# A change to a kernel

A Trainium2 kernel in raw Bass. Each change is traced through the code before it is run; then its result is given, and at the end why.

## The inputs

From the reference program:

~~~python
kernel_name = 'mk_macaron_d1_jaxref_r8_8792a2'
~~~

The reference program's inputs, by name, type and shape:

~~~text
L0_attn_hidden_states: float32 [8, 512, 128]
L0_attn_attention_mask: int32 [4, 512]
L0_attn_Wk: float32 [128, 128]
L0_attn_bk: float32 [128]
L0_attn_Wka: float32 [128, 128]
L0_attn_bka: float32 [128]
L0_attn_Wv: float32 [128, 128]
L0_attn_bv: float32 [128]
L0_attn_gamma: float32 [128]
L0_attn_beta: float32 [128]
L0_ffn_W_fc: float32 [512, 128]
L0_ffn_W_proj: float32 [128, 512]
~~~

## The kernel

This version passes the check below. Parts that the changes do not touch are left out, as marked.

~~~python
import math
from contextlib import ExitStack
import numpy as np
import concourse.bass as bass
from concourse import mybir
P = 128
F32 = mybir.dt.float32
F32R = mybir.dt.float32r
BF16 = mybir.dt.bfloat16
U8, U16, I32, FP8 = mybir.dt.uint8, mybir.dt.uint16, mybir.dt.int32, mybir.dt.float8e4
I32 = mybir.dt.int32
ALU = mybir.AluOpType
ACT = mybir.ActivationFunctionType
AXIS = mybir.AxisListType
LN_EPS = 1e-5
SPIKE_DECAY, SPIKE_THRESHOLD, SPIKE_STEPS = 0.9, 1.0, 5
FF_JOBS = [("first", b) for b in range(7)] + \
          [("second", 0)] + \
          [("first", 7)] + \
          [("second", b) for b in range(1, 8)]
ATT_STEP = [3, 4, 5, 7, 8, 9, 10, 11]
CONTRACT_ORDER = (0, 1, 2, 3)
DVE_SQUARES = [(0,), ()]
LAST_DVE_SQUARES = (1,)
POOL_SQUARES = [(0,), ()]
SIGN_ADDS = [4, 0]
POOL_SIGN_ADDS = [0, 2]
FP8_STEP = 2.0**-9
ATT_SETS = 3
class FeedForward:
    def __init__(self, i):
        self.layer, self.batch = FF_JOBS[i]
        self.index, self.lane, self.turn = i, i % 2, i // 2
        self.dve_squares = DVE_SQUARES[i in ATT_STEP] if i < len(FF_JOBS) - 2 else LAST_DVE_SQUARES
        self.pool_squares = [c for c in POOL_SQUARES[i in ATT_STEP] if c not in self.dve_squares]
        self.act_squares = [c for c in CONTRACT_ORDER if c not in self.dve_squares and c not in self.pool_squares]
        self.sign_adds = SIGN_ADDS[i in ATT_STEP]
        self.pool_sign_adds = POOL_SIGN_ADDS[i in ATT_STEP]
    def before(self, amount):
        return sum(amount(FeedForward(k)) for k in range(self.lane, self.index, 2))
def feed_forward(i):
    return [FeedForward(i)] if 0 <= i < len(FF_JOBS) else []
def attention(i):
    return [ATT_STEP.index(i)] if i in ATT_STEP else []
# ... lines 45 to 52 left out
def spike_levels():
    levels = []
    for k in range(1, SPIKE_STEPS + 1):
        low, high = (int(np.float32(v).view(np.uint32)) for v in (0.1, 2.0))
        while high - low > 1:
            mid = (low + high) // 2
            if spike_count(np.uint32(mid).view(np.float32)) >= k:
                high = mid
            else:
                low = mid
        levels.append(np.uint32(low).view(np.float32))
    return levels
def sign_form(level):
    ulp = 2.0 ** (int(np.floor(np.log2(level))) - 23)
    middle2 = 2 * int(float(level) / ulp) + 1
    for k in range(1, 4096):
        scale = 2**23 + k
        product = scale * middle2
        bias = float(np.float32(product * ulp * 2.0**-24))
        off = abs(int(bias / ulp * 2.0**24) - product)
        if off < 2**21:
            return scale * 2.0**-23, -bias
    raise ValueError("no scale separates the two")
# ... lines 76 to 80 left out
    half, middle = reach, 1.0
    for _ in range(50):
        middle = (1 + middle**2 * half**2 - half**4 / 8) ** 0.25
# ... lines 84 to 91 left out
    log_scale = -math.log(2) * 2.0**-23
    log_bias = math.log(2) * (127 - mu) + math.log(middle)
    return log_scale, log_bias, root, centre, c0 - centre**2
def macaron_kernel(nc, x, wk, bk, wka, bka, wv, bv, gamma, beta, w_fc, w_proj, out):
    NB, S, D = x.shape
    NT = S // P
    FF = w_fc.shape[0]
    NC = FF // P
    HALF = S // 2
    assert D == P and S == 512 and FF == 512
    assert sorted(FF_JOBS) == sorted((l, b) for l in ("first", "second") for b in range(NB))
    for b in range(NB):
        assert FF_JOBS.index(("first", b)) + 3 <= ATT_STEP[b] <= FF_JOBS.index(("second", b)) - 3
    KEY_SCALE = float(1.0 / np.sqrt(np.float32(D)))
    LEVELS = [sign_form(level) for level in spike_levels()]
    NL = len(LEVELS)
    LOG_SCALE, LOG_BIAS, ROOT, CENTRE, REST = inverse_form()
    RESIDUAL_STEP = 0.5 / SPIKE_STEPS
    WARM_UP, WARM_UP_TURN, WARM_UP_FIRST = 14, 8, 10
    STEPS = len(FF_JOBS) + 3
    FIRST_STEP = -3
    EPS_OF = {0: LN_EPS, 1: LN_EPS, "att": LN_EPS * LN_EPS / (1.0 + LN_EPS)}
    ATT_GAMMA_SCALE = 1.0 / math.sqrt(1.0 + LN_EPS)
    with ExitStack() as ctx:
        def sb(name, shape, dtype=F32):
            return ctx.enter_context(nc.sbuf_tensor(name, shape, dtype))
        def sem(name):
            return ctx.enter_context(nc.semaphore(name))
        def bank(name):
            return ctx.enter_context(nc.psum_tensor(name, [P, 512], F32))
        LANES = (0, 1)
        KINDS = (0, 1, "att")
        hidden = [bank(f"hidden{c}") for c in range(NC)]
        count_bank = hidden[NC - 1]
        work = [bank(f"work{l}") for l in LANES]
        att_work, att_value = bank("att_work"), bank("att_value")
        ident = sb("ident", [P, P])
        ident16 = sb("ident16", [P, P], BF16)
        ones = sb("ones", [P, S])
        minus_half = sb("minus_half", [P, NT])
# ... lines 132 to 137 left out
        proj_t = sb("proj_t", [P, NC, P])
# ... lines 139 to 144 left out
        x_of = {k: [sb(f"x_{k}_{b}", [P, NT, P]) for b in range(NB)] for k in ("first", "att", "second", "out")}
        NEXT = {"first": "att", "second": "out"}
# ... lines 147 to 155 left out
        square = [sb(f"square{l}", [P, NC, S]) for l in LANES]
        signs = [sb(f"signs{l}", [P, NL, S], U8) for l in LANES]
        sign_sum = [sb(f"sign_sum{l}", [P, S], U8) for l in LANES]
# ... lines 159 to 180 left out
        fc_hi_made, fc_ready, proj_ready = sem("fc_hi_made"), sem("fc_ready"), sem("proj_ready")
# ... lines 182 to 184 left out
        out_stored = sem("out_stored")
        def sems(name, kinds):
            return {k: sem(f"{name}_{k}") for k in kinds}
# ... lines 188 to 195 left out
        signs_made = sems("signs_made", LANES)
        sign_sum_made, pool_sum_made = sems("sign_sum_made", LANES), sems("pool_sum_made", LANES)
        x_made = sems("x_made", ("att", "second", "out"))
        key_mm, value_mm, att_mm = sem("key_mm"), sem("value_mm"), sem("att_mm")
        weight_made, sum_made, guess_made = sem("weight_made"), sem("sum_made"), sem("guess_made")
        weight_key_made, guess_sum_made = sem("weight_key_made"), sem("guess_sum_made")
        guess_share_made, off_square_made = sem("guess_share_made"), sem("off_square_made")
        near_share_made, share_key_made = sem("near_share_made"), sem("share_key_made")
        guess_consts_made = sem("guess_consts_made")
        pooled_made, attended_made, attended_turned = sem("pooled_made"), sem("attended_made"), sem("attended_turned")
        def flat(tile):
            return tile[:].rearrange("p t d -> p (t d)")
        def wait_relu(engine, j, c):
            engine.wait_ge(relu_made[j.lane], NC * j.turn + c + 1)
        def wait_dve_square(engine, j, c):
            engine.wait_ge(squares_dve[j.lane], j.before(lambda k: len(k.dve_squares)) + j.dve_squares.index(c) + 1)
        x_tiles = x.rearrange("b (t p) d -> b p t d", p=P)
        out_tiles = out.rearrange("b (t p) d -> b p t d", p=P)
        block = ctx.enter_context(nc.Block())
        @block.sync
        def _(sp):
            sp.dma_start(x_of["first"][0][:], x_tiles[0]).then_inc(x_loaded[0], 16)
            sp.dma_start(proj_raw[:], w_proj.rearrange("d (c f) -> d c f", f=P)).then_inc(proj_loaded, 16)
            sp.dma_start(x_of["first"][1][:], x_tiles[1]).then_inc(x_loaded[1], 16)
            for k, w in enumerate((wk, wv, wka)):
                sp.dma_start(att_raw[:, k, :], w).then_inc(att_loaded, 16)
            sp.dma_start(x_of["first"][2][:], x_tiles[2]).then_inc(x_loaded[2], 16)
            for k, v in enumerate((bk, bv, bka, gamma, beta)):
                sp.dma_start(vectors[:, k:k + 1], v.rearrange("(p a) -> p a", a=1)).then_inc(vectors_loaded, 16)
            for b in range(3, NB):
                sp.dma_start(x_of["first"][b][:], x_tiles[b]).then_inc(x_loaded[b], 16)
            for b in range(NB):
                sp.wait_ge(x_made["out"], b + 1)
                sp.dma_start(out_tiles[b], x_of["out"][b][:]).then_inc(out_stored, 16)
            sp.wait_ge(out_stored, 16 * NB)
        @block.gpsimd
        def _(pool):
            nc.gpsimd.memset(ident[:], 0.0).then_inc(zeros_made, 1)
# ... lines 234 to 249 left out
            def ff_normalise(j):
                normalise(j.lane, j.turn, x_of[j.layer][j.batch], by_dve=j.index == 0)
            def att_normalise(b):
                normalise("att", b, x_of["att"][b])
            def ff_squares(j):
                for c in j.pool_squares:
                    wait_relu(pool, j, c)
                    nc.gpsimd.tensor_tensor(square[j.lane][:, c, :], relu[j.lane][:, c, :], relu[j.lane][:, c, :],
                                            ALU.mult).then_inc(squares_pool[j.lane], 1)
            def ff_pool_sum(j, k):
                if k <= j.pool_sign_adds:
                    pool.wait_ge(signs_made[j.lane], NL * j.turn + k + 1)
                    so_far = signs[j.lane][:, 0, :]
                    if k > 1:
                        so_far = sign_sum[j.lane][:]
                        pool.wait_ge(pool_sum_made[j.lane], j.before(lambda other: other.pool_sign_adds) + k - 1)
                    elif j.turn:
                        pool.wait_ge(count_made[j.lane], j.turn)
                    nc.gpsimd.tensor_tensor(sign_sum[j.lane][:].bitcast(I32), so_far.bitcast(I32),
                                            signs[j.lane][:, k, :].bitcast(I32),
                                            ALU.add).then_inc(pool_sum_made[j.lane], 1)
            def att_guess_sum(b):
                pool.wait_ge(guess_made, b + 1)
                if b >= 2:
                    pool.wait_ge(share_key_made, b - 1)
                nc.gpsimd.tensor_tensor(guess_sum[b % 2][:], weight_sum[b % ATT_SETS][:], guess[b % 2][:],
                                        ALU.mult).then_inc(guess_sum_made, 1)
            def att_guess_share(b):
                pool.wait_ge(weight_key_made, b + 1)
                if b >= 2:
                    pool.wait_ge(near_share_made, b - 1)
                nc.gpsimd.tensor_tensor(guess_share[b % 2][:], weight_key[b % 2][:], guess[b % 2][:],
                                        ALU.mult).then_inc(guess_share_made, 1)
            for i in range(FIRST_STEP, STEPS):
                for j in feed_forward(i - 1):
                    ff_pool_sum(j, 1)
                for b in attention(i - 1):
                    att_guess_share(b)
                for j in feed_forward(i - 1):
                    ff_pool_sum(j, 2)
                for b in attention(i + 1):
                    att_normalise(b)
                for j in feed_forward(i + 2):
                    ff_normalise(j)
                for b in attention(i):
                    att_guess_sum(b)
                for j in feed_forward(i + 1):
                    ff_squares(j)
        @block.scalar
        def _(act):
            act.dma_start(fc_raw[:], w_fc.rearrange("(c p) d -> p c d", p=P)).then_inc(fc_loaded, 16)
# ... lines 301 to 303 left out
            def ff_relu(j, c):
                act.wait_ge(hidden_made[j.lane], NC * j.turn + c + 1)
                nc.scalar.activation(relu[j.lane][:, c, :], hidden[c][:], ACT.Relu).then_inc(relu_made[j.lane], 1)
            def ff_square(j, c):
                if c in j.act_squares:
                    wait_relu(act, j, c)
                    nc.scalar.activation(square[j.lane][:, c, :], relu[j.lane][:, c, :],
                                         ACT.Square).then_inc(squares_act[j.lane], 1)
            def ff_sign(j, k):
                if k == 0:
                    act.wait_ge(y_made[j.lane], j.turn + 1)
                if k == 0 and j.turn:
                    act.wait_ge(count_made[j.lane], j.turn)
                scale, bias = LEVELS[k]
                nc.scalar.activation(signs[j.lane][:, k, :], work[j.lane][:], ACT.Sign, bias=bias,
                                     scale=scale).then_inc(signs_made[j.lane], 1)
            def att_part_hi(b):
                act.wait_ge(turned["att"], b + 1)
                if b >= ATT_SETS:
                    act.wait_ge(value_mm, b - ATT_SETS + 1)
                nc.scalar.activation(att_hi[b % ATT_SETS][:], att_work[:], ACT.Copy).then_inc(hi_made["att"], 1)
# ... lines 325 to 333 left out
            def att_guess(b):
                act.wait_ge(sum_made, b + 1)
                if b == 0:
                    act.wait_ge(guess_consts_made, 2)
                if b >= 2:
                    act.wait_ge(guess_share_made, b - 1)
                nc.scalar.activation(guess[b % 2][:], weight_sum[b % ATT_SETS][:].bitcast(I32), ACT.Exp,
                                     bias=log_bias[:, 0:1], scale=LOG_SCALE).then_inc(guess_made, 1)
            def att_off_square(b):
                act.wait_ge(guess_sum_made, b + 1)
                if b >= 2:
                    act.wait_ge(near_share_made, b - 1)
                nc.scalar.activation(off_square[b % 2][:], guess_sum[b % 2][:], ACT.Square,
                                     bias=off_centre[:, 0:1]).then_inc(off_square_made, 1)
# ... lines 348 to 351 left out
            for i in range(FIRST_STEP, STEPS):
                for b in attention(i - 1):
                    att_guess(b)
                for j in feed_forward(i - 1):
                    ff_sign(j, 0)
                for b in attention(i):
                    att_part_hi(b)
                for j in feed_forward(i - 1):
                    ff_sign(j, 1)
                for j in feed_forward(i):
                    ff_relu(j, 0)
                for j in feed_forward(i - 1):
                    ff_sign(j, 2)
                for j in feed_forward(i):
                    ff_relu(j, 1)
                    ff_square(j, 0)
                for j in feed_forward(i - 1):
                    ff_sign(j, 3)
                for j in feed_forward(i):
                    ff_square(j, 1)
                for b in attention(i):
                    att_weight(b)
                for b in attention(i - 1):
                    att_off_square(b)
                for j in feed_forward(i):
                    ff_relu(j, 2)
                for j in feed_forward(i - 1):
                    ff_sign(j, 4)
                for j in feed_forward(i):
# ... lines 381 to 386 left out
        def _(dve):
# ... lines 388 to 408 left out
            def att_layer_norm(b):
                dve.wait_ge(x_made["att"], b + 1)
                layer_norm("att", b, x_of["att"][b])
            def first_normalise(j):
                dve.wait_ge(rstd_made[j.lane], 1)
                for t in range(NT):
                    nc.vector.tensor_scalar(normed[j.lane][:, t, :], x_of[j.layer][j.batch][:, t, :],
                                            neg_mean[j.lane][:, t:t + 1], rstd[j.lane][:, t:t + 1], ALU.add,
                                            ALU.mult).then_inc(normed_made[j.lane], 1)
            def ff_lo(j):
                dve.wait_ge(hi_made[j.lane], j.turn + 1)
                nc.vector.tensor_tensor(in_lo[j.lane][:], work[j.lane][:], in_hi[j.lane][:].bitcast(F32),
                                        ALU.subtract).then_inc(lo_made[j.lane], 1)
            def att_part_lo(b):
                dve.wait_ge(hi_made["att"], b + 1)
                nc.vector.tensor_tensor(att_lo[b % ATT_SETS][:], att_work[:], att_hi[b % ATT_SETS][:].bitcast(F32),
                                        ALU.subtract).then_inc(lo_made["att"], 1)
            def ff_dve_square(j, c):
                if c in j.dve_squares:
                    wait_relu(dve, j, c)
                    nc.vector.tensor_tensor(square[j.lane][:, c, :], relu[j.lane][:, c, :], relu[j.lane][:, c, :],
                                            ALU.mult).then_inc(squares_dve[j.lane], 1)
            def ff_sum_sign(j, k):
                if k <= j.sign_adds:
                    dve.wait_ge(signs_made[j.lane], NL * j.turn + k + 1)
                    so_far = signs[j.lane][:, 0, :]
                    if k > 1:
                        so_far = sign_sum[j.lane][:]
                        dve.wait_ge(sign_sum_made[j.lane], j.before(lambda other: other.sign_adds) + k - 1)
                    nc.vector.tensor_tensor(sign_sum[j.lane][:].bitcast(U16), so_far.bitcast(U16),
                                            signs[j.lane][:, k, :].bitcast(U16), ALU.add).then_inc(sign_sum_made[j.lane], 1)
            def ff_add(j):
                dve.wait_ge(count_made[j.lane], j.turn + 1)
                nc.vector.scalar_tensor_tensor(
                    flat(x_of[NEXT[j.layer]][j.batch]), count_bank[:], RESIDUAL_STEP / FP8_STEP,
                    flat(x_of[j.layer][j.batch]), ALU.mult, ALU.add).then_inc(x_made[NEXT[j.layer]], 1)
            def att_sum(b):
                dve.wait_ge(weight_made, b + 1)
                nc.vector.tensor_tensor_scan(weight_sum[b % ATT_SETS][:], ones[:], weight[b % ATT_SETS][:], 0.0,
                                             ALU.mult, ALU.add).then_inc(sum_made, 1)
            def att_weight_key(b):
                dve.wait_ge(key_mm, b + 1)
                if b >= 2:
                    dve.wait_ge(guess_share_made, b - 1)
                nc.vector.scalar_tensor_tensor(weight_key[b % 2][:], att_work[:], kv_bias[:, 0:1],
                                               weight[b % ATT_SETS][:], ALU.add,
                                               ALU.mult).then_inc(weight_key_made, 1)
            def att_near_share(b):
                dve.wait_ge(off_square_made, b + 1)
                dve.wait_ge(guess_share_made, b + 1)
                if b:
                    dve.wait_ge(share_key_made, b)
                nc.vector.scalar_tensor_tensor(near_share[:], off_square[b % 2][:], REST, guess_share[b % 2][:],
                                               ALU.add, ALU.mult).then_inc(near_share_made, 1)
            def att_share_key(b):
                dve.wait_ge(near_share_made, b + 1)
                if b:
                    dve.wait_ge(pooled_made, b)
                nc.vector.scalar_tensor_tensor(share_key[:], guess_sum[b % 2][:], ROOT, near_share[:],
                                               ALU.subtract, ALU.mult).then_inc(share_key_made, 1)
            def att_pool(b):
                dve.wait_ge(share_key_made, b + 1)
                nc.vector.tensor_tensor_scan(pooled[:], ones[:], share_key[:], 0.0, ALU.mult,
                                             ALU.subtract).then_inc(pooled_made, 1)
            def att_product(b):
                dve.wait_ge(pooled_made, b + 1)
                dve.wait_ge(value_mm, b + 1)
                if b:
                    dve.wait_ge(attended_turned, b)
                nc.vector.scalar_tensor_tensor(attended[:], att_value[:], kv_bias[:, 1:2], pooled[:],
                                               ALU.add, ALU.mult).then_inc(attended_made, 1)
            def att_add(b):
                dve.wait_ge(attended_turned, b + 1)
                nc.vector.tensor_tensor(flat(x_of["second"][b]), att_value[:], flat(x_of["att"][b]), ALU.add).then_inc(x_made["second"], 1)
            def fc_split_ident():
                dve.wait_ge(ident_made, 1)
                nc.vector.tensor_copy(ident16[:], ident[:]).then_inc(ident16_made, 1)
            def fc_low_part():
                dve.wait_ge(fc_hi_made, 1)
                nc.vector.tensor_tensor(flat(fc_lo), hidden[2][:], flat(fc_hi).bitcast(F32),
                                        ALU.subtract).then_inc(fc_ready, 1)
# ... lines 490 to 514 left out
            nc.vector.memset(off_centre[:], -CENTRE).then_inc(guess_consts_made, 1)
            nc.vector.memset(log_bias[:], LOG_BIAS).then_inc(guess_consts_made, 1)
            for i in range(FIRST_STEP, STEPS):
                for j in feed_forward(i - 2):
                    ff_sum_sign(j, 1)
                    ff_sum_sign(j, 2)
                for b in attention(i - 3):
                    att_add(b)
                for j in feed_forward(i):
                    if j.index == 0:
                        ff_lo(j)
                for j in feed_forward(i + 1):
                    ff_layer_norm(j)
                    if j.index == 0:
                        fc_split_ident()
                        first_normalise(j)
                for b in attention(i - 1):
                    att_sum(b)
                for b in attention(i - 2):
                    att_near_share(b)
                for b in attention(i - 1):
                    att_weight_key(b)
                for j in feed_forward(i - 2):
                    ff_sum_sign(j, 3)
                    ff_sum_sign(j, 4)
                for b in attention(i - 2):
                    att_share_key(b)
                for j in feed_forward(i):
                    if j.index > 0:
                        ff_lo(j)
                for b in attention(i - 2):
                    att_pool(b)
                for j in feed_forward(i - 2):
                    ff_add(j)
                for b in attention(i - 2):
                    att_product(b)
                for b in attention(i):
                    att_part_lo(b)
                for j in feed_forward(i):
                    ff_dve_square(j, 1)
                    ff_dve_square(j, 0)
                for b in attention(i + 1):
                    att_layer_norm(b)
                if i == -1:
                    fc_low_part()
                if i == 0:
                    attention_weights()
# ... lines 562 to 566 left out
        def _(pe):
            def product(dst, w_hi, w_lo, x_hi, x_lo, wait_lo=None):
                nc.tensor.matmul(dst, w_lo, x_hi, start=True, stop=False)
                nc.tensor.matmul(dst, w_hi, x_hi, start=False, stop=False)
                if wait_lo:
                    pe.wait_ge(*wait_lo)
                return nc.tensor.matmul(dst, w_hi, x_lo, start=False, stop=True)
            def ff_turn(j):
                if j.turn:
                    pe.wait_ge(signs_made[j.lane], NL * j.turn)
                for t in range(NT):
                    pe.wait_ge(normed_made[j.lane], NT * j.turn + t + 1)
                    last = nc.tensor.transpose(work[j.lane][:, t * P:(t + 1) * P], normed[j.lane][:, t, :], ident[:])
                last.then_inc(turned[j.lane], 1)
            def ff_expand(j, c):
                if c == 0:
                    pe.wait_ge(hi_made[j.lane], j.turn + 1)
                for last in feed_forward(j.index - 1):
                    wait_relu(pe, last, c)
                if hidden[c] is count_bank:
                    for last in feed_forward(j.index - 2):
                        pe.wait_ge(x_made[NEXT[last.layer]], last.batch + 1)
                product(hidden[c][:], fc_hi[:, c, :], fc_lo[:, c, :], in_hi[j.lane][:],
                        in_lo[j.lane][:], (lo_made[j.lane], j.turn + 1) if c == 0 else None
                        ).then_inc(hidden_made[j.lane], 1)
            def ff_contract(j, c):
                if j.index == 0:
                    pe.wait_ge(proj_ready, 1)
                if c in j.dve_squares:
                    wait_dve_square(pe, j, c)
                elif c in j.act_squares:
                    made = j.before(lambda k: len(k.act_squares)) + j.act_squares.index(c) + 1
                    pe.wait_ge(squares_act[j.lane], made)
                else:
                    made = j.before(lambda k: len(k.pool_squares)) + j.pool_squares.index(c) + 1
                    pe.wait_ge(squares_pool[j.lane], made)
                mm = nc.tensor.matmul(work[j.lane][:], proj_t[:, c, :], square[j.lane][:, c, :],
                                      start=(c == CONTRACT_ORDER[0]), stop=(c == CONTRACT_ORDER[-1]))
                if c == CONTRACT_ORDER[-1]:
                    mm.then_inc(y_made[j.lane], 1)
            def ff_count(j):
                adds = j.sign_adds + j.pool_sign_adds
                addends = [sign_sum[j.lane][:]] + [signs[j.lane][:, k, :] for k in range(adds + 1, NL)]
                if j.sign_adds:
                    pe.wait_ge(sign_sum_made[j.lane], j.before(lambda other: other.sign_adds) + j.sign_adds)
                else:
                    made = j.before(lambda other: other.pool_sign_adds) + j.pool_sign_adds
                    pe.wait_ge(pool_sum_made[j.lane], made)
                if adds < NL - 1:
                    pe.wait_ge(signs_made[j.lane], NL * (j.turn + 1))
                for last in feed_forward(j.index + 1) or [j]:
                    wait_relu(pe, last, NC - 1)
                for t in range(NT):
                    tokens = slice(t * P, (t + 1) * P)
                    for k, addend in enumerate(addends):
                        last = nc.tensor.matmul(count_bank[:, tokens], addend[:, tokens].bitcast(FP8), ident16[:],
                                                start=(k == 0), stop=(k == len(addends) - 1))
                last.then_inc(count_made[j.lane], 1)
# ... lines 625 to 634 left out
            def att_key_attention(b):
                pe.wait_ge(lo_made["att"], b + 1)
                att_mm_of(b, 2, att_work[:]).then_inc(att_mm, 1)
            def att_keys(b):
                pe.wait_ge(weight_made, b + 1)
                att_mm_of(b, 0, att_work[:]).then_inc(key_mm, 1)
            def att_values(b):
                if b:
                    pe.wait_ge(x_made["second"], b)
                att_mm_of(b, 1, att_value[:]).then_inc(value_mm, 1)
            def att_turn_back(b):
                pe.wait_ge(attended_made, b + 1)
                for t in range(NT):
                    last = nc.tensor.transpose(att_value[:, t * P:(t + 1) * P], attended[:, t * P:(t + 1) * P], ident[:])
                last.then_inc(attended_turned, 1)
# ... lines 650 to 662 left out
            for i in range(FIRST_STEP, STEPS):
                for j in feed_forward(i):
                    ff_turn(j)
                for j in feed_forward(i - 1):
                    ff_contract(j, 2)
                    ff_contract(j, 3)
                for b in attention(i):
                    att_turn(b)
                for j in feed_forward(i - 2):
                    ff_count(j)
                if i == 0:
                    for _ in range(WARM_UP_FIRST):
                        nc.tensor.transpose(hidden[0][:, 0:P], ident[:], ident[:])
                    pe.wait_ge(fc_ready, 1)
                for j in feed_forward(i):
                    ff_expand(j, 0)
                    ff_expand(j, 1)
                if i == 0:
                    pe.wait_ge(ident16_made, 1)
                    pe.wait_ge(att_loaded, 16 * 3)
                    for a in range(3):
# ... lines 684 to 698 left out
                for j in feed_forward(i):
                    ff_expand(j, 2)
                    ff_expand(j, 3)
                for b in attention(i - 2):
                    att_turn_back(b)
                for b in attention(i):
                    att_key_attention(b)
                for j in feed_forward(i):
                    ff_contract(j, 0)
                    ff_contract(j, 1)
                for b in attention(i):
                    att_keys(b)
                for b in attention(i - 1):
                    att_values(b)
_INS = ["L0_attn_hidden_states", "L0_attn_Wk", "L0_attn_bk", "L0_attn_Wka", "L0_attn_bka", "L0_attn_Wv",
        "L0_attn_bv", "L0_attn_gamma", "L0_attn_beta", "L0_ffn_W_fc", "L0_ffn_W_proj"]
def kernel(**inputs):
# ... lines 716 to 721 left out
    for name in _INS:
        a = _np.ascontiguousarray(inputs[name])
        arrays[f"in_{name}_dram"] = a
        args.append(nc.dram_tensor(f"in_{name}_dram", a.shape, _mybir.dt.from_np(a.dtype), kind="ExternalInput").ap())
    shape = inputs["L0_attn_hidden_states"].shape
    out = nc.dram_tensor("out_0_dram", shape, _mybir.dt.float32, kind="ExternalOutput").ap()
# ... lines 728 to 731 left out
~~~

## The check

Each version is built for the chip and then run in the instruction-level simulator with its race detector on. The run must end, and the outputs must be finite and agree with the reference within bounds. A version can fail by a data race, a semaphore race, a deadlock, NaN or inf, wrong values, a read of memory that it has not written, or a refusal by the build. The simulator fills memory that was never written with NaN and refuses most reads of bytes that still belong to an earlier tile.

## Change 1, to the kernel above

~~~diff
--- before.py
+++ after.py
@@ -21,9 +21,10 @@
 ATT_STEP = [3, 4, 5, 7, 8, 9, 10, 11]
 CONTRACT_ORDER = (0, 1, 2, 3)
 DVE_SQUARES = [(0,), ()]
-LAST_DVE_SQUARES = (1,)
+NEXT_TO_LAST_DVE_SQUARES = (1,)
+LAST_SQUARES = {"pool": (0,), "dve": (1, 2), "act": (3,)}
 POOL_SQUARES = [(0,), ()]
-SIGN_ADDS = [4, 0]
+SIGN_ADDS = [4, 2]
 POOL_SIGN_ADDS = [0, 2]
 FP8_STEP = 2.0**-9
 ATT_SETS = 3
@@ -31,11 +32,18 @@
     def __init__(self, i):
         self.layer, self.batch = FF_JOBS[i]
         self.index, self.lane, self.turn = i, i % 2, i // 2
-        self.dve_squares = DVE_SQUARES[i in ATT_STEP] if i < len(FF_JOBS) - 2 else LAST_DVE_SQUARES
+        self.dve_squares = DVE_SQUARES[i in ATT_STEP] if i < len(FF_JOBS) - 2 else NEXT_TO_LAST_DVE_SQUARES
         self.pool_squares = [c for c in POOL_SQUARES[i in ATT_STEP] if c not in self.dve_squares]
         self.act_squares = [c for c in CONTRACT_ORDER if c not in self.dve_squares and c not in self.pool_squares]
         self.sign_adds = SIGN_ADDS[i in ATT_STEP]
         self.pool_sign_adds = POOL_SIGN_ADDS[i in ATT_STEP]
+        self.is_last = i == len(FF_JOBS) - 1
+        if self.is_last:
+            self.pool_squares, self.dve_squares, self.act_squares = (LAST_SQUARES[e] for e in ("pool", "dve", "act"))
+        self.by_pairs = i >= len(FF_JOBS) - 2
+        self.sign_parts = 5
+        if self.by_pairs:
+            self.sign_parts, self.sign_adds, self.pool_sign_adds = 3, 2, 0
     def before(self, amount):
         return sum(amount(FeedForward(k)) for k in range(self.lane, self.index, 2))
 def feed_forward(i):
@@ -92,6 +100,21 @@
     log_scale = -math.log(2) * 2.0**-23
     log_bias = math.log(2) * (127 - mu) + math.log(middle)
     return log_scale, log_bias, root, centre, c0 - centre**2
+def pair_form(low, high):
+    def after(value):
+        return np.uint32(int(value.view(np.uint32)) + 1).view(np.float32)
+    def stepped(scale, value, bias):
+        return np.float32(float(scale) * float(value) + float(bias))
+    near = int(np.float32(1 / (float(high) - float(low))).view(np.uint32))
+    for off in sorted(range(-64, 65), key=abs):
+        scale = np.uint32(near + off).view(np.float32)
+        middle = np.float32(0.5 - float(scale) * (float(low) + float(after(low))) / 2)
+        for ulps in range(-3, 4):
+            bias = np.uint32(int(middle.view(np.uint32)) + ulps).view(np.float32)
+            if (stepped(scale, low, bias) <= 0.5 < stepped(scale, after(low), bias)
+                    and stepped(scale, high, bias) < 1.5 <= stepped(scale, after(high), bias)):
+                return float(scale), float(bias)
+    raise ValueError("no scale meets both levels")
 def macaron_kernel(nc, x, wk, bk, wka, bka, wv, bv, gamma, beta, w_fc, w_proj, out):
     NB, S, D = x.shape
     NT = S // P
@@ -103,8 +126,11 @@
     for b in range(NB):
         assert FF_JOBS.index(("first", b)) + 3 <= ATT_STEP[b] <= FF_JOBS.index(("second", b)) - 3
     KEY_SCALE = float(1.0 / np.sqrt(np.float32(D)))
-    LEVELS = [sign_form(level) for level in spike_levels()]
+    SPIKE_LEVELS = spike_levels()
+    LEVELS = [sign_form(level) for level in SPIKE_LEVELS]
     NL = len(LEVELS)
+    STAIRS = [(ACT.Relu, pair_form(*SPIKE_LEVELS[0:2])), (ACT.Sign, LEVELS[4]),
+              (ACT.Relu, pair_form(*SPIKE_LEVELS[2:4]))]
     LOG_SCALE, LOG_BIAS, ROOT, CENTRE, REST = inverse_form()
     RESIDUAL_STEP = 0.5 / SPIKE_STEPS
     WARM_UP, WARM_UP_TURN, WARM_UP_FIRST = 14, 8, 10
@@ -125,6 +151,8 @@
         count_bank = hidden[NC - 1]
         work = [bank(f"work{l}") for l in LANES]
         att_work, att_value = bank("att_work"), bank("att_value")
+        last_lane = (len(FF_JOBS) - 1) % 2
+        y_tiles = [work[last_lane], att_work, att_value, hidden[0]]
         ident = sb("ident", [P, P])
         ident16 = sb("ident16", [P, P], BF16)
         ones = sb("ones", [P, S])
@@ -196,6 +224,8 @@
         signs_made = sems("signs_made", LANES)
         sign_sum_made, pool_sum_made = sems("sign_sum_made", LANES), sems("pool_sum_made", LANES)
         x_made = sems("x_made", ("att", "second", "out"))
+        y_tile_made, sign_tile_made = sem("y_tile_made"), sem("sign_tile_made")
+        first_pair_added, sum_tile_made, x_tile_made = sem("first_pair_added"), sem("sum_tile_made"), sem("x_tile_made")
         key_mm, value_mm, att_mm = sem("key_mm"), sem("value_mm"), sem("att_mm")
         weight_made, sum_made, guess_made = sem("weight_made"), sem("sum_made"), sem("guess_made")
         weight_key_made, guess_sum_made = sem("weight_key_made"), sem("guess_sum_made")
@@ -224,10 +254,13 @@
                 sp.dma_start(vectors[:, k:k + 1], v.rearrange("(p a) -> p a", a=1)).then_inc(vectors_loaded, 16)
             for b in range(3, NB):
                 sp.dma_start(x_of["first"][b][:], x_tiles[b]).then_inc(x_loaded[b], 16)
-            for b in range(NB):
+            for b in range(NB - 1):
                 sp.wait_ge(x_made["out"], b + 1)
                 sp.dma_start(out_tiles[b], x_of["out"][b][:]).then_inc(out_stored, 16)
-            sp.wait_ge(out_stored, 16 * NB)
+            for t in range(NT):
+                sp.wait_ge(x_tile_made, t + 1)
+                sp.dma_start(out_tiles[NB - 1][:, t, :], x_of["out"][NB - 1][:, t, :]).then_inc(out_stored, 16)
+            sp.wait_ge(out_stored, 16 * (NB - 1 + NT))
         @block.gpsimd
         def _(pool):
             nc.gpsimd.memset(ident[:], 0.0).then_inc(zeros_made, 1)
@@ -258,7 +291,7 @@
                                             ALU.mult).then_inc(squares_pool[j.lane], 1)
             def ff_pool_sum(j, k):
                 if k <= j.pool_sign_adds:
-                    pool.wait_ge(signs_made[j.lane], NL * j.turn + k + 1)
+                    pool.wait_ge(signs_made[j.lane], j.before(lambda other: other.sign_parts) + k + 1)
                     so_far = signs[j.lane][:, 0, :]
                     if k > 1:
                         so_far = sign_sum[j.lane][:]
@@ -283,8 +316,8 @@
             for i in range(FIRST_STEP, STEPS):
                 for j in feed_forward(i - 1):
                     ff_pool_sum(j, 1)
-                for b in attention(i - 1):
-                    att_guess_share(b)
+                for j in feed_forward(i):
+                    ff_squares(j)
                 for j in feed_forward(i - 1):
                     ff_pool_sum(j, 2)
                 for b in attention(i + 1):
@@ -292,9 +325,8 @@
                 for j in feed_forward(i + 2):
                     ff_normalise(j)
                 for b in attention(i):
+                    att_guess_share(b)
                     att_guess_sum(b)
-                for j in feed_forward(i + 1):
-                    ff_squares(j)
         @block.scalar
         def _(act):
             act.dma_start(fc_raw[:], w_fc.rearrange("(c p) d -> p c d", p=P)).then_inc(fc_loaded, 16)
@@ -309,13 +341,26 @@
                     wait_relu(act, j, c)
                     nc.scalar.activation(square[j.lane][:, c, :], relu[j.lane][:, c, :],
                                          ACT.Square).then_inc(squares_act[j.lane], 1)
+            def last_signs():
+                for t in range(NT):
+                    tokens = slice(t * P, (t + 1) * P)
+                    act.wait_ge(y_tile_made, t + 1)
+                    for k, (func, (scale, bias)) in enumerate(STAIRS):
+                        nc.scalar.activation(signs[last_lane][:, k, tokens], y_tiles[t][:, 0:P], func, bias=bias,
+                                             scale=scale).then_inc(sign_tile_made, 1)
             def ff_sign(j, k):
+                if j.is_last:
+                    if k == 0:
+                        last_signs()
+                    return
                 if k == 0:
                     act.wait_ge(y_made[j.lane], j.turn + 1)
                 if k == 0 and j.turn:
                     act.wait_ge(count_made[j.lane], j.turn)
-                scale, bias = LEVELS[k]
-                nc.scalar.activation(signs[j.lane][:, k, :], work[j.lane][:], ACT.Sign, bias=bias,
+                if k >= j.sign_parts:
+                    return
+                func, (scale, bias) = STAIRS[k] if j.by_pairs else (ACT.Sign, LEVELS[k])
+                nc.scalar.activation(signs[j.lane][:, k, :], work[j.lane][:], func, bias=bias,
                                      scale=scale).then_inc(signs_made[j.lane], 1)
             def att_part_hi(b):
                 act.wait_ge(turned["att"], b + 1)
@@ -352,28 +397,26 @@
             for i in range(FIRST_STEP, STEPS):
                 for b in attention(i - 1):
                     att_guess(b)
-                for j in feed_forward(i - 1):
-                    ff_sign(j, 0)
                 for b in attention(i):
                     att_part_hi(b)
                 for j in feed_forward(i - 1):
+                    ff_sign(j, 0)
                     ff_sign(j, 1)
                 for j in feed_forward(i):
                     ff_relu(j, 0)
                 for j in feed_forward(i - 1):
                     ff_sign(j, 2)
                 for j in feed_forward(i):
+                    ff_square(j, 0)
                     ff_relu(j, 1)
-                    ff_square(j, 0)
-                for j in feed_forward(i - 1):
-                    ff_sign(j, 3)
-                for j in feed_forward(i):
-                    ff_square(j, 1)
                 for b in attention(i):
                     att_weight(b)
+                for j in feed_forward(i - 1):
+                    ff_sign(j, 3)
                 for b in attention(i - 1):
                     att_off_square(b)
                 for j in feed_forward(i):
+                    ff_square(j, 1)
                     ff_relu(j, 2)
                 for j in feed_forward(i - 1):
                     ff_sign(j, 4)
@@ -428,16 +471,66 @@
                     wait_relu(dve, j, c)
                     nc.vector.tensor_tensor(square[j.lane][:, c, :], relu[j.lane][:, c, :], relu[j.lane][:, c, :],
                                             ALU.mult).then_inc(squares_dve[j.lane], 1)
+            def ff_sum_pairs(j, k):
+                if k > j.sign_adds:
+                    return
+                made = j.before(lambda other: other.sign_adds) + k - 1
+                dve.wait_ge(signs_made[j.lane], j.before(lambda other: other.sign_parts) + k + 1)
+                so_far = signs[j.lane][:, 1, :]
+                if k > 1:
+                    so_far = sign_sum[j.lane][:]
+                    dve.wait_ge(sign_sum_made[j.lane], made)
+                nc.vector.scalar_tensor_tensor(sign_sum[j.lane][:], signs[j.lane][:, 2 * (k - 1), :], 2.0, so_far,
+                                               ALU.min, ALU.add).then_inc(sign_sum_made[j.lane], 1)
+            def last_first_pair(j, t):
+                tokens = slice(t * P, (t + 1) * P)
+                dve.wait_ge(sign_tile_made, 3 * t + 2)
+                nc.vector.scalar_tensor_tensor(sign_sum[j.lane][:, tokens], signs[j.lane][:, 0, tokens], 2.0,
+                                               signs[j.lane][:, 1, tokens], ALU.min,
+                                               ALU.add).then_inc(first_pair_added, 1)
+            def last_second_pair(j, t):
+                tokens = slice(t * P, (t + 1) * P)
+                dve.wait_ge(sign_tile_made, 3 * t + 3)
+                dve.wait_ge(first_pair_added, t + 1)
+                nc.vector.scalar_tensor_tensor(sign_sum[j.lane][:, tokens], signs[j.lane][:, 2, tokens], 2.0,
+                                               sign_sum[j.lane][:, tokens], ALU.min,
+                                               ALU.add).then_inc(sum_tile_made, 1)
+            def last_add(j, t):
+                tokens = slice(t * P, (t + 1) * P)
+                dve.wait_ge(sum_tile_made, t + 1)
+                nc.vector.scalar_tensor_tensor(x_of["out"][j.batch][:, t, :], sign_sum[j.lane][:, tokens],
+                                               RESIDUAL_STEP, x_of["second"][j.batch][:, t, :], ALU.mult,
+                                               ALU.add).then_inc(x_tile_made, 1)
+            def last_tiles(j):
+                for t in range(NT):
+                    last_first_pair(j, t)
+                    if t:
+                        last_add(j, t - 1)
+                    last_second_pair(j, t)
+                last_add(j, NT - 1)
             def ff_sum_sign(j, k):
-                if k <= j.sign_adds:
-                    dve.wait_ge(signs_made[j.lane], NL * j.turn + k + 1)
+                if j.is_last:
+                    if k == 1:
+                        last_tiles(j)
+                    return
+                if j.by_pairs:
+                    ff_sum_pairs(j, k)
+                    return
+                n = k - j.pool_sign_adds
+                if 1 <= n <= j.sign_adds:
+                    dve.wait_ge(signs_made[j.lane], j.before(lambda other: other.sign_parts) + k + 1)
                     so_far = signs[j.lane][:, 0, :]
                     if k > 1:
                         so_far = sign_sum[j.lane][:]
-                        dve.wait_ge(sign_sum_made[j.lane], j.before(lambda other: other.sign_adds) + k - 1)
+                    if n > 1:
+                        dve.wait_ge(sign_sum_made[j.lane], j.before(lambda other: other.sign_adds) + n - 1)
+                    elif j.pool_sign_adds:
+                        dve.wait_ge(pool_sum_made[j.lane], j.before(lambda other: other.pool_sign_adds) + k - 1)
                     nc.vector.tensor_tensor(sign_sum[j.lane][:].bitcast(U16), so_far.bitcast(U16),
                                             signs[j.lane][:, k, :].bitcast(U16), ALU.add).then_inc(sign_sum_made[j.lane], 1)
             def ff_add(j):
+                if j.is_last:
+                    return
                 dve.wait_ge(count_made[j.lane], j.turn + 1)
                 nc.vector.scalar_tensor_tensor(
                     flat(x_of[NEXT[j.layer]][j.batch]), count_bank[:], RESIDUAL_STEP / FP8_STEP,
@@ -515,11 +608,6 @@
             nc.vector.memset(off_centre[:], -CENTRE).then_inc(guess_consts_made, 1)
             nc.vector.memset(log_bias[:], LOG_BIAS).then_inc(guess_consts_made, 1)
             for i in range(FIRST_STEP, STEPS):
-                for j in feed_forward(i - 2):
-                    ff_sum_sign(j, 1)
-                    ff_sum_sign(j, 2)
-                for b in attention(i - 3):
-                    att_add(b)
                 for j in feed_forward(i):
                     if j.index == 0:
                         ff_lo(j)
@@ -528,33 +616,46 @@
                     if j.index == 0:
                         fc_split_ident()
                         first_normalise(j)
+                for j in feed_forward(i - 2):
+                    ff_sum_sign(j, 1)
                 for b in attention(i - 1):
                     att_sum(b)
+                for j in feed_forward(i - 2):
+                    ff_sum_sign(j, 2)
+                for j in feed_forward(i - 1):
+                    if j.is_last:
+                        ff_dve_square(j, 1)
+                        ff_dve_square(j, 2)
                 for b in attention(i - 2):
                     att_near_share(b)
+                for j in feed_forward(i - 2):
+                    ff_sum_sign(j, 3)
+                for b in attention(i - 2):
+                    att_share_key(b)
                 for b in attention(i - 1):
                     att_weight_key(b)
                 for j in feed_forward(i - 2):
-                    ff_sum_sign(j, 3)
                     ff_sum_sign(j, 4)
                 for b in attention(i - 2):
-                    att_share_key(b)
+                    att_pool(b)
                 for j in feed_forward(i):
                     if j.index > 0:
                         ff_lo(j)
-                for b in attention(i - 2):
-                    att_pool(b)
-                for j in feed_forward(i - 2):
-                    ff_add(j)
                 for b in attention(i - 2):
                     att_product(b)
                 for b in attention(i):
                     att_part_lo(b)
-                for j in feed_forward(i):
-                    ff_dve_square(j, 1)
-                    ff_dve_square(j, 0)
+                for j in feed_forward(i - 2):
+                    ff_add(j)
                 for b in attention(i + 1):
                     att_layer_norm(b)
+                for b in attention(i - 2):
+                    att_add(b)
+                for j in feed_forward(i):
+                    ff_dve_square(j, 0)
+                for j in feed_forward(i):
+                    if not j.is_last:
+                        ff_dve_square(j, 1)
                 if i == -1:
                     fc_low_part()
                 if i == 0:
@@ -573,7 +674,7 @@
                 return nc.tensor.matmul(dst, w_hi, x_lo, start=False, stop=True)
             def ff_turn(j):
                 if j.turn:
-                    pe.wait_ge(signs_made[j.lane], NL * j.turn)
+                    pe.wait_ge(signs_made[j.lane], j.before(lambda other: other.sign_parts))
                 for t in range(NT):
                     pe.wait_ge(normed_made[j.lane], NT * j.turn + t + 1)
                     last = nc.tensor.transpose(work[j.lane][:, t * P:(t + 1) * P], normed[j.lane][:, t, :], ident[:])
@@ -589,9 +690,7 @@
                 product(hidden[c][:], fc_hi[:, c, :], fc_lo[:, c, :], in_hi[j.lane][:],
                         in_lo[j.lane][:], (lo_made[j.lane], j.turn + 1) if c == 0 else None
                         ).then_inc(hidden_made[j.lane], 1)
-            def ff_contract(j, c):
-                if j.index == 0:
-                    pe.wait_ge(proj_ready, 1)
+            def wait_square(j, c):
                 if c in j.dve_squares:
                     wait_dve_square(pe, j, c)
                 elif c in j.act_squares:
@@ -600,21 +699,50 @@
                 else:
                     made = j.before(lambda k: len(k.pool_squares)) + j.pool_squares.index(c) + 1
                     pe.wait_ge(squares_pool[j.lane], made)
+            def ff_contract(j, c):
+                if j.index == 0:
+                    pe.wait_ge(proj_ready, 1)
+                if j.is_last:
+                    if c == 0:
+                        wait_square(j, 0)
+                        for t in range(NT):
+                            last_contract(j, t, 0)
+                    return
+                wait_square(j, c)
                 mm = nc.tensor.matmul(work[j.lane][:], proj_t[:, c, :], square[j.lane][:, c, :],
                                       start=(c == CONTRACT_ORDER[0]), stop=(c == CONTRACT_ORDER[-1]))
                 if c == CONTRACT_ORDER[-1]:
                     mm.then_inc(y_made[j.lane], 1)
+            def last_contract(j, t, c):
+                if c == 0 and y_tiles[t] is att_work:
+                    pe.wait_ge(weight_key_made, NB)
+                if c == 0 and y_tiles[t] is att_value:
+                    pe.wait_ge(x_made["second"], NB)
+                mm = nc.tensor.matmul(y_tiles[t][:, 0:P], square[j.lane][:, c, t * P:(t + 1) * P], proj_t[:, c, :],
+                                      start=(c == 0), stop=(c == NC - 1))
+                if c == NC - 1:
+                    mm.then_inc(y_tile_made, 1)
+            def last_contract_tiles(j):
+                order = [(0, 1), (1, 1), (0, 2), (0, 3), (1, 2), (1, 3), (2, 1), (2, 2), (2, 3), (3, 1), (3, 2), (3, 3)]
+                waited = set()
+                for t, c in order:
+                    if c not in waited:
+                        wait_square(j, c)
+                        waited.add(c)
+                    last_contract(j, t, c)
             def ff_count(j):
-                adds = j.sign_adds + j.pool_sign_adds
-                addends = [sign_sum[j.lane][:]] + [signs[j.lane][:, k, :] for k in range(adds + 1, NL)]
+                if j.is_last:
+                    return
+                adds = j.pool_sign_adds + j.sign_adds
+                addends = [sign_sum[j.lane][:]] + [signs[j.lane][:, k, :] for k in range(adds + 1, j.sign_parts)]
                 if j.sign_adds:
                     pe.wait_ge(sign_sum_made[j.lane], j.before(lambda other: other.sign_adds) + j.sign_adds)
                 else:
                     made = j.before(lambda other: other.pool_sign_adds) + j.pool_sign_adds
                     pe.wait_ge(pool_sum_made[j.lane], made)
-                if adds < NL - 1:
-                    pe.wait_ge(signs_made[j.lane], NL * (j.turn + 1))
-                for last in feed_forward(j.index + 1) or [j]:
+                if adds < j.sign_parts - 1:
+                    pe.wait_ge(signs_made[j.lane], j.before(lambda other: other.sign_parts) + j.sign_parts)
+                for last in feed_forward(j.index + 1):
                     wait_relu(pe, last, NC - 1)
                 for t in range(NT):
                     tokens = slice(t * P, (t + 1) * P)
@@ -665,18 +793,27 @@
                     ff_turn(j)
                 for j in feed_forward(i - 1):
                     ff_contract(j, 2)
-                    ff_contract(j, 3)
                 for b in attention(i):
                     att_turn(b)
+                for j in feed_forward(i - 1):
+                    ff_contract(j, 3)
                 for j in feed_forward(i - 2):
                     ff_count(j)
+                for j in feed_forward(i - 1):
+                    if j.is_last:
+                        last_contract_tiles(j)
                 if i == 0:
                     for _ in range(WARM_UP_FIRST):
                         nc.tensor.transpose(hidden[0][:, 0:P], ident[:], ident[:])
                     pe.wait_ge(fc_ready, 1)
                 for j in feed_forward(i):
                     ff_expand(j, 0)
+                for b in attention(i - 2):
+                    att_turn_back(b)
+                for j in feed_forward(i):
                     ff_expand(j, 1)
+                for b in attention(i):
+                    att_key_attention(b)
                 if i == 0:
                     pe.wait_ge(ident16_made, 1)
                     pe.wait_ge(att_loaded, 16 * 3)
@@ -699,17 +836,14 @@
                 for j in feed_forward(i):
                     ff_expand(j, 2)
                     ff_expand(j, 3)
-                for b in attention(i - 2):
-                    att_turn_back(b)
-                for b in attention(i):
-                    att_key_attention(b)
+                for b in attention(i - 1):
+                    att_values(b)
                 for j in feed_forward(i):
                     ff_contract(j, 0)
-                    ff_contract(j, 1)
                 for b in attention(i):
                     att_keys(b)
-                for b in attention(i - 1):
-                    att_values(b)
+                for j in feed_forward(i):
+                    ff_contract(j, 1)
 _INS = ["L0_attn_hidden_states", "L0_attn_Wk", "L0_attn_bk", "L0_attn_Wka", "L0_attn_bka", "L0_attn_Wv",
         "L0_attn_bv", "L0_attn_gamma", "L0_attn_beta", "L0_ffn_W_fc", "L0_ffn_W_proj"]
 def kernel(**inputs):
~~~

### Trace

1. Hunks in order.
- Constants and class: `NEXT_TO_LAST_DVE_SQUARES`, `LAST_SQUARES`, `SIGN_ADDS = [4, 2]`, `is_last`, `by_pairs`, `sign_parts`.
- `pair_form`, `STAIRS`: scale and bias of a two-level stair.
- `y_tiles`: banks work[1], att_work, att_value, hidden[0]. Five new semaphores.
- SP: batch 7 leaves in four tiles.
- Pool: squares at `feed_forward(i)`; `att_guess_share` at `attention(i)`, now before `att_guess_sum`.
- ACT: `last_signs`, pairs, reordered loop.
- DVE: pair sums, last tiles, split sign adds, reordered loop, `att_add` at i-2.
- PE: `wait_square`, tiled last contract, count changes, reordered loop.

2. Job data. There are 16 jobs and i runs from -3 to 18. Job 15 is lane 1, turn 7, pool (0,), DVE (1, 2), ACT (3,). Job 14 is lane 0, DVE (1,), pool [0], ACT [2, 3], three sign parts. Attention jobs have all squares on ACT, two pool adds, two DVE adds.

3. Do the sign counts agree after the split? For an attention job, `n = k - j.pool_sign_adds` gives -1 and 0 at k=1, 2 (skipped), then 1 and 2. At k=3 the wait is `pool_sum_made` at before+2, exactly the second pool add; at k=4 it is `sign_sum_made` at before+1. `ff_count` has adds = 4, one addend, and waits for before+2. For job 14, `before(sign_parts)` is 7*5 = 35; k=1 waits for 37 and k=2 for 38, and three signs are made. `ff_turn(15)` waits for 35 on lane 1. All are met.

4. Can the new pool order free `guess` too early? `att_guess(b)` waits `guess_share_made` at b-1, which used to cover `att_guess_sum(b-2)` because the sum came first. Now the sum follows the share. The read is still covered: ACT earlier ran `att_off_square(b-2)`, which has `act.wait_ge(guess_sum_made, b + 1)`, that is b-1 for that set, before `att_guess(b)`. `weight_sum[b % 3]` is held the same way, since DVE's `att_near_share(b)` waits for `off_square_made` long before `att_sum(b+3)`.

5. Does the pool order deadlock? For an attention at step s, pool step s waits on `weight_key_made` from DVE step s+1.
- Before it, DVE step s+1 runs `ff_layer_norm(s+2)`, sums of job s-1 through k=3, `att_sum(s)`, and near_share and share_key of s-1.
- The sums need pool adds at the front of pool step s, ahead of the share. The share and sum of s-1 were pool step s-1. `off_square(s-1)` is ACT step s, whose inputs are DVE step s and pool s-1.
- `key_mm(s)` is PE step s. `ff_normalise(s+2)` in pool step s also waits on DVE step s+1, ahead of the same point.
No printed wait points forward into pool step s+1. The inside of `ff_layer_norm` and `normalise` is left out.

6. PE against DVE at a middle step, i=9. PE: `ff_turn(9)`, contract(8,2), `att_turn`, contract(8,3), count(7), expand(9,0), turn_back for step 7, expand(9,1), key attention, expand 2 and 3, values for step 8, contract(9,0), keys, contract(9,1).
- DVE reaches `att_product` for step 7 after `ff_lo(9)`; it needs `value_mm` from PE step 8. Turn_back then proceeds.
- `att_part_lo` needs ACT `att_part_hi`, which needs `att_turn`, already issued.
- expand(9,3) waits for `ff_add(7)`, placed after `att_part_lo`, whose count is already on PE.
- `att_values` for step 8 waits for `x_made["second"]` from `att_add` for step 7, late in DVE step 9, fed by turn_back earlier on PE.
No cycle closes.

7. Is `att_add` early enough for its consumer? Batch 3 has ATT_STEP 7 and second job 11: the add is in DVE step 9, the layer norm in step 10. Batch 7 is 11 and 15: steps 13 and 14. For `att_layer_norm` of batch 7, `ff_add(8)` in step 10 precedes it within that step.

8. Are the last job's banks free at the four `last_contract(j, t, 0)` calls in PE step 15? PE first waits for the pool square of chunk 0, hence relu(15,0), hence expand(15,0), which waited `hi_made` and `lo_made`. That releases work[1] and hidden[0]. `weight_key_made` at NB releases att_work; `x_made["second"]` at NB releases att_value. Count(14) goes to hidden[3], another bank. The groups therefore sit in four banks, and the Trainium skill's PSUM page says `first_mm` clears only its own bank. Each group has c=0 with start, then 1, 2, 3 in the order list, so its last matmul raises `y_tile_made`, tile 0 first and tile 3 last.

9. Are the last squares made? DVE count before job 15 on lane 1 is 2 (jobs 1 and 13), so chunks 1 and 2 wait for 3 and 4; both are issued in DVE step 16 under `feed_forward(i - 1)`. In step 15, `ff_dve_square(15, 0)` skips and chunk 1 is guarded. Pool waits for 1. ACT waits for 5*4 + 2*3 + 1 = 27; the line that squares chunk 3 is in a left-out run.

10. `last_signs` drops the `count_made` wait: can it overwrite signs still read for job 13? `y_tile_made` comes from a matmul behind count(13), and the skill's TensorE page states that matmuls complete in program order. Count(13) waited for the DVE sums that read the signs. The same chain covers `sign_sum[1]`.

11. Last tiles on DVE, t=0: waits 2, then 3 and `first_pair_added` 1, then `sum_tile_made` 1. At t=3: 11, 12, 4, 4. ACT makes 12 signs. The result is token-major because `square` is now the stationary operand, so `RESIDUAL_STEP` times the count adds directly to `x_of["second"][7][:, t, :]`. Seven `x_made["out"]` increments serve SP's batches 0 to 6; then 16*(7+4) = 176 is the final wait, met by 11 stores. No wait remains on job 15's `signs_made`, `count_made` or eighth `x_made["out"]`.

12. Values of the stairs. `pair_form` puts the lower level at 0.5 and the upper at 1.5, so a nearest-even conversion to U8 gives 0, 1, then 2 or more, and `ALU.min` with 2.0 caps it. Pairs (0,1), (2,3) and Sign for level 4 give 0 to 5, the same count. The conversion's rounding and its saturation above 255 are assumptions: the Trainium skill does not say. The existing Sign into U8 already relies on -1 becoming a harmless value. The search should find a scale; the exact levels rest on the left-out `spike_count`.

13. Operands. ACT reads PSUM and writes U8 to SBUF; DVE reads and writes SBUF; pool touches no PSUM. Relu with an immediate bias is the same form as the existing Sign call, and the ScalarE page allows immediate scale and bias. Whether the builder needs such a bias known beforehand is not printed.

14. Forecast. No race, cycle or missing producer was found. The riskiest new access is the early write to hidden[0], att_work and att_value, closed by `wait_square(j, 0)` and the two waits in `last_contract`. The residual doubt is the U8 rounding and the new biases. A pass is expected.

Verdict before the run: it passes the check (chance of passing: 79 in 100).

### Result

The version failed with a data race.

~~~text
RaceCondition: Single-core race (core 0)
READ(guess0) without proper synchronization with prior op WRITE(guess0) which is Activation instruction #55, but this READ is only synchronized with Activation instructions through #47.
Prior Instruction I-481 : ACT Activation wait:S[guess_consts_made]>=2 out=[dt.float32@guess0_set:[[512, 128], [1, 512]]] in=[dt.int32@weight_sum0_set:[[512, 128], [1, 512]], dt.float32@log_bias_set:[[1, 128], [1, 1]], -0.00000008262958294867817, 0] func=ActivationFunctionType.Exp  update:S[guess_made]++1
Current Instruction I-157 :  PL TensorTensor wait:S[weight_key_made]>=1 out=[dt.float32@guess_share0_set:[[512, 128], [1, 512]]] in=[dt.float32@weight_key0_set:[[512, 128], [1, 512]], dt.float32@guess0_set:[[512, 128], [1, 512]]] op=AluOpType.mult  update:S[guess_share_made]++1
~~~

## Trying a fix

The Pool product of `att_guess_share(0)` (I-157) reads `guess0` without being ordered after its writer, the Exp of `att_guess(0)` (I-481, Activation #55). Its wait, `weight_key_made` >= 1, reaches Activation only through #47: `att_weight_key` follows `key_mm`, the weights and DVE's earlier waits, such as the one in `ff_sum_sign(2, 3)` for the sign that is #47, and none of these depends on `guess_made`. Before the change, `att_guess_sum(b)`, which waits for `guess_made` at b + 1, ran one Pool step before the share, so that wait covered both reads. The added `att_guess_share(b)` line above `att_guess_sum(b)` removed that cover for every b. The repair can put the `guess_made` wait before the share. Exchanging the two calls does so and keeps both at `attention(i)`; a second wait inside the share would also do. The other printed reader of `guess` keeps its own wait.

~~~diff
--- before.py
+++ after.py
@@ -326,6 +326,6 @@
                     ff_normalise(j)
                 for b in attention(i):
+                    att_guess_sum(b)
                     att_guess_share(b)
-                    att_guess_sum(b)
         @block.scalar
         def _(act):
~~~

Pool now passes `guess_made` at b + 1 before either product, so each share follows its Exp. The sum also waits for `share_key_made` at b - 1, from two attentions back, and `att_guess` needs `att_sum`, which DVE issues before `att_weight_key`; no cycle appears. Reuse of `guess` stays covered by `guess_share_made` and `att_off_square`. What remains is a fault hidden behind this one: left-out waits under the reordered loops, or the U8 rounding of the stairs. Chance of passing: 86 in 100.

The patched version passed the check.

The pass confirms that the reported race is gone and that no second fault hid behind it in the simulator; the patched version was not run on a chip. The exchange cures the fault: the wait for `guess_made` again precedes both reads. It gives up the share-before-sum order of the change, so the share now also queues behind the sum and its `share_key_made` wait. Both calls keep their place at `attention(i)`.

## Why change 1 failed

A read needs an ordering after the write that produced its operand. A wait on a different product supplies one only if the increments it counts are ordered after the write. Those of `weight_key_made` are not ordered after the Exp that writes `guess`.

A chip could be harmed too: the Trainium skill's overview states that engines synchronise only through semaphores, so Pool could read stale `guess`.

The trace in hindsight. Step 4 missed the fault, though what it found about the reuse of `guess` and `weight_sum` holds. It noted "Now the sum follows the share" but asked only whether `guess` is freed too early, the write after read. It never asked whether the share's read still follows the write. Listing the share's own waits, `weight_key_made` and, for b >= 2, `near_share_made`, shows no `guess_made`. Following `weight_key_made` back through `key_mm` and `weight_made` leads to ACT's `att_weight`, one step before `att_guess`.

Step 5 walked the same queue for cycles only; its finding that no printed wait points forward into the next Pool step stands. Step 14 is false where it says that no race was found and names the early writes to the last job's banks as the riskiest access. The counts of steps 3, 9 and 11 recount correctly. Steps 12 and 13 left the U8 rounding and the biases open; the patched version passes the check with them.

To carry over. When two functions on one queue swap places, list the waits each had inherited from the other, and check that every operand of the one now first is still ordered after its producer, by a wait of its own or by another chain of waits, and do not check only the freeing of its buffers.
